# A change to a kernel

A Trainium2 kernel in raw Bass. Each change is traced through the code before it is run; then its result is given, and at the end why.

## The inputs

From the reference program:

~~~python
kernel_name = 'mk_gps_d1_gnn_r8_f2d083'
~~~

The reference program's inputs, by name, type and shape:

~~~text
x: float32 [6250, 256]
src: int32 [100000]
dst: int32 [100000]
edge_type_4: int32 [100000]
L0_gnn_edge_emb: float32 [4, 256]
L0_gnn_Wq: float32 [256, 256]
L0_gnn_bq: float32 [256]
L0_gnn_Wk: float32 [256, 256]
L0_gnn_bk: float32 [256]
L0_gnn_Wv: float32 [256, 256]
L0_gnn_bv: float32 [256]
L0_gnn_Ws: float32 [256, 256]
L0_gnn_bs: float32 [256]
L0_mix_w_qkv: float32 [256, 768]
L0_mix_b_qkv: float32 [768]
L0_mix_norm_g: float32 [256]
L0_mix_norm_b: float32 [256]
L0_mix_w_fc1: float32 [256, 768]
L0_mix_b_fc1: float32 [768]
L0_mix_w_fc2: float32 [768, 256]
L0_mix_b_fc2: float32 [256]
L0_ffn_Wr: float32 [256, 8]
L0_ffn_br: float32 [8]
L0_ffn_W1: float32 [8, 256, 256]
L0_ffn_b1: float32 [8, 256]
L0_ffn_g1: float32 [8, 256]
L0_ffn_be1: float32 [8, 256]
L0_ffn_m1: float32 [8, 256]
L0_ffn_v1: float32 [8, 256]
L0_ffn_W2: float32 [8, 256, 256]
L0_ffn_b2: float32 [8, 256]
L0_ffn_g2: float32 [8, 256]
L0_ffn_be2: float32 [8, 256]
L0_ffn_m2: float32 [8, 256]
L0_ffn_v2: float32 [8, 256]
L0_ffn_Wo: float32 [8, 256, 256]
L0_ffn_bo: float32 [8, 256]
~~~

## The kernel

This version passes the check below. Parts that the changes do not touch are left out, as marked.

~~~python
from contextlib import ExitStack
import concourse.bass as bass
from concourse import mybir
ALU = mybir.AluOpType
ACT = mybir.ActivationFunctionType
AX_X = mybir.AxisListType.X
F32 = mybir.dt.float32
BF16 = mybir.dt.bfloat16
F32R = mybir.dt.float32r
I32 = mybir.dt.int32
U32 = mybir.dt.uint32
P = 128
BIG_NEG = -1.0e30
# ... lines 14 to 16 left out
def gps_layer_kernel(nc, x, src, dst, etype, edge_emb, Wq, bq, Wk, bk, Wv, bv, Ws, bs,
# ... lines 18 to 22 left out
    H, C = 4, 64
# ... lines 24 to 31 left out
    AC = D + H
# ... lines 33 to 54 left out
    HG = G // 2
    NHF = 2 * NGR
    PIECES = 8
    NPOS = NW + HG
    X0 = NPOS * AC - NW * D
    SL = 2 * D + H
    KP = 16
# ... lines 62 to 64 left out
    LOT = (CELLS + 1) * AC
    CH = 8
    CS = CH * HG
    NCH = NHF // CH
    LAG = CH + 3
    WL = H * (CS + 1)
    SHIFT = 3
    U = 2 * KP
    TURNS = NHF // U
    LAST = NHF + LAG + 1
    assert NW % 7 == 0 and NW == NG * TG + 1 and NE == 8 and NHF % CH == 0 and KP % CH == 0 and U % PIECES == 0
    assert TURNS * U // PIECES == NG and (NG + 1) * PIECES + SHIFT < NHF and CS * H <= P
# ... lines 77 to 83 left out
    def row_cells(i):
        return range(AC * cell(i), AC * cell(i) + D), range(AC * cell(i) + D, AC * cell(i) + SL)
    for i in range(CELLS):
        for d in range(1, 2 * CELLS):
            new = range(AC * cell(i + d), AC * cell(i + d) + SL)
# ... lines 89 to 108 left out
    def dense(c, m):
        return m * (U // PIECES) + (c - SHIFT) // PIECES, (c - SHIFT) % PIECES
    FC1 = {3: (0, 1), 4: (2, 3), 5: (4, 5)}
    FC2 = {4: (0,), 5: (1,), 6: (2, 3), 7: (4, 5)}
    with ExitStack() as ctx:
# ... lines 114 to 116 left out
        def sem(name):
            if name not in sems:
                sems[name] = ctx.enter_context(nc.semaphore(name))
            return sems[name]
        nodes = sb("nodes", [P, NPOS * AC], F32)
        ident = sb("ident", [P, P], F32)
        iota_f = sb("iota_f", [P, P], F32)
        ones_row = sb("ones_row", [1, P], F32)
# ... lines 125 to 200 left out
        pen = [mid(f"pen{b}", [CS * H, P + 8], F32) for b in range(2)]
# ... lines 202 to 204 left out
        zeros = mid("zeros", [P, AC], BF16)
        open_f = mid("open_f", [P, H], F32)
        tab_box = mid("tab_box", [P, 3 * (WL + 2)], F32)
        alpha = [mid(f"alpha{b}", [P, CS * H], F32) for b in range(2)]
        ohT = [mid(f"ohT{b}", [P, HG * P], F32) for b in range(2)]
        relq = [mid(f"relq{b}", [P, HG * P], BF16) for b in range(4)]
        segF = mid("segF", [CS * H, P], F32)
        segB = mid("segB", [CS * H, P], F32)
        segD = mid("segD", [CS * H, P], F32)
# ... lines 214 to 234 left out
        FREE = HG * LOT + 2 * HG * P + AC // 2 + H + 3 * (WL + 2)
        assert 2 * WE == 4 * D + AN and 2 * WT <= HELD
        assert FREE <= 4 * WE + 8 * WT and 4 * WE + 9 * WT + 1024 <= FREE + 2 * CS * H + 2 * HG * P + 2 * HG * P
        f_zT = nodes[:, NW * AC:NW * AC + WT]
        assert WT <= (NPOS - NW) * AC
        ps = ctx.enter_context(nc.psum_tensor("ps", [P, 8 * 512], F32))
        wrow, slot_w, base_w = [row_box[32 * i:32 * i + 1, 0:n].bitcast(U32) for i, n in ((1, NSP), (2, NSP), (3, NHF))]
        WE2 = WL + 2
        tab = tab_box[0:1, :]
        links_row = row_box[0:1, 0:2 * WE2]
        run_f = row_box[0:1, 2 * WE2:3 * WE2]
        run_b = row_box[0:1, 3 * WE2:4 * WE2 + 2]
        carry = row_box[0:1, 4 * WE2 + 2:4 * WE2 + 2 + 2 * CS * H]
        open_m = row_box[0:1, 4 * WE2 + 2 + 2 * CS * H:4 * WE2 + 2 + 2 * CS * H + 2 * H]
        assert 4 * WE2 + 2 + 2 * CS * H + 2 * H <= NSP
        def bank(i, a=0, b=512):
# ... lines 251 to 335 left out
        def kvh(i):
            return ring[:, :].rearrange("p (g a) -> p g a", a=LOT)[:, :, AC * cell(i):AC * cell(i) + SL]
# ... lines 338 to 340 left out
        PS_AL = bank(0, AC, AC + P)
        PS_END = [bank(b, AC, AC + CS * H)[0:1, :] for b in (1, 3)]
        PS_ENDS = ps[0:1, 512:512 * 5].rearrange("p (a x) -> p a x", a=2)[:, :, AC:AC + CS * H]
        PS_CAR = bank(0, AC + P, AC + P + 2)
        PS_OPEN = bank(0, AC + P + 4, AC + P + 4 + H)
        PS_EX = bank(2, AC, AC + CS * H)
# ... lines 347 to 374 left out
        def nodes_of(g, n):
            return nodes[:, FSTART[g] * AC:(FSTART[g] + n) * AC].rearrange("p (t a) -> p t a", a=AC)
# ... lines 377 to 383 left out
        def _(sp):
# ... lines 385 to 448 left out
            sp.sem_inc(sem("stored"), CREDIT)
            def landed(t):
                sp.wait_ge(sem(f"tile_moves{t % 4}"), t // 4 * 48 + 48)
                sp.sem_inc(sem("stored"), 1)
# ... lines 453 to 473 left out
            def chunk_load(k, b):
                for h in range(H):
                    sp.dma_start(pen[b][h * CS:(h + 1) * CS, 0:P + 1], penD[ds(k * CS, CS), :]).then_inc(sem(f"chunk_in{b}"), 16)
            def tab_load(k):
                for a in range(3):
                    sp.dma_start(tab[:, WE2 * a + 1:WE2 * a + 1 + WL].rearrange("p (h s) -> p h s", h=H)[:, :, 0:CS],
                                 tabD[a:a + 1, ds(k * CS, CS)].unsqueeze(1).broadcast_to([1, H, CS])).then_inc(sem("tab_in"), 16)
# ... lines 481 to 491 left out
            def step(i, c, m):
# ... lines 493 to 496 left out
                if c % CH == 1 and (not known or i < NHF):
                    k = m * (U // CH) + c // CH
# ... lines 499 to 501 left out
                if c % CH == 4 and (not known or i < NHF):
                    k = m * (U // CH) + c // CH
# ... lines 504 to 508 left out
                if c % KP == 2 and (not known or KP <= i < NHF - KP):
                    b = c // KP
                    for h in range(KVS):
                        s_, seen = kv_seen(i - 3 - h)
                        sp.wait_ge(sem(s_), seen)
# ... lines 514 to 528 left out
            for i in range(NHF):
                step(i, i % U, i // U)
# ... lines 531 to 535 left out
            sp.wait_ge(sem("al_T"), NCH)
# ... lines 537 to 569 left out
        def _(pool):
# ... lines 571 to 574 left out
            pool.memset(ident[:, :], 0.0).then_inc(sem("ident"), 1)
            pool.wait_ge(sem("ident"), 1)
            pool.affine_select(out=ident[:, :], in_=ident[:, :], compare_op=ALU.not_equal, fill=1.0,
                               base=0, pattern=[[-1, P]], channel_multiplier=1).then_inc(sem("ident"), 1)
            pool.memset(ones[:, :], 1.0).then_inc(sem("iotas"), 1)
            pool.memset(ones_row[:, :], 1.0).then_inc(sem("iotas"), 1)
            pool.memset(nodes[:, 0:HG * AC], 0.0).then_inc(sem("acc_zero"), 1)
            pool.memset(links_row[:, :], BIG_NEG).then_inc(sem("acc_zero"), 1)
# ... lines 583 to 589 left out
            def moved(ins):
# ... lines 591 to 593 left out
                pool.sem_inc(sem("sort_seen"), 1)
# ... lines 595 to 616 left out
            _, unsorted = nc.values_load_multi_w_load_instructions(o_flag, engines=(pool.engine,), min_val=0, max_val=1)
# ... lines 618 to 666 left out
            pool.sem_inc(sem("edges_sorted"), 1)
# ... lines 668 to 683 left out
            settled(pool.memset(tabs[1].rearrange("p (k s) -> p k s", s=CS)[:, :, CS - 1:CS], 0.0))
            settled(pool.tensor_copy(tabs[2], joined))
            for t in tabs:
                settled(pool.tensor_scalar(t, t, -BIG_NEG, BIG_NEG, ALU.mult, ALU.add))
# ... lines 688 to 696 left out
            ck = lambda t: t[:, 0:NCH * CS].rearrange("p (k s) -> p k s", s=CS)[:, :, 0]
# ... lines 698 to 702 left out
            pool.sem_inc(sem("marks_made"), 1)
# ... lines 704 to 706 left out
            def gather(i, c, m):
# ... lines 708 to 713 left out
                if i == 2:
                    pool.memset(zeros[:, :], 0.0).then_inc(sem("pass_zero"), 1)
                    pool.memset(tab[:, :], BIG_NEG).then_inc(sem("pass_zero"), 1)
                pool.sem_inc(sem("begun"), 1)
# ... lines 718 to 721 left out
            for i in range(NHF):
                gather(i, i % U, i // U)
        @block.scalar
        def _(act):
            act.wait_ge(sem("ident"), 2)
            act.activation(pick, ident[:, :], ACT.Copy).then_inc(sem("steps_in"), 1)
            act.wait_ge(sem("hist_keys"), 1)
            act.activation(lo_rows, lo_f, ACT.Copy).then_inc(sem("steps_in"), 1)
# ... lines 730 to 744 left out
            act.activation(endF, ps[0:1, 0:NSP], ACT.Copy).then_inc(sem("ends_sb"), 1)
            act.activation(endL, ps[0:1, 1024:1024 + NSP], ACT.Copy).then_inc(sem("ends_sb"), 1)
            act.wait_ge(sem("hist_ps"), done(2 * HI3 - 1))
            act.activation(stepped, bank(4, 0, NK), ACT.Copy).then_inc(sem("ends_sb"), 1)
            act.sem_inc(sem("xs_in"), CREDIT)
            act.wait_ge(sem("w_in"), 224)
            act.activation(w_up, w_gnn, ACT.Copy).then_inc(sem("w_upper"), 1)
            def take_x(t, k):
                act.wait_ge(sem("gram_ps"), reuse(t, 2))
                act.activation(xs[k][:, 0:D], xnode(t), ACT.Copy).then_inc(sem("xs_in"), 1)
# ... lines 755 to 760 left out
            def turned(b):
# ... lines 762 to 765 left out
                act.activation(r4T[b % 2][:, 0:n], bank(2, 0, n)[0:3 * NTYPE, :], ACT.Copy).then_inc(sem("r4T_sb"), 1)
            def upper(b):
# ... lines 768 to 771 left out
                for i in range(NF):
                    last = act.activation(xU[b % 2][:, i * QW:i * QW + n], bank(i, 0, n), ACT.Copy)
# ... lines 774 to 786 left out
            def mix_turned(g, n):
                act.wait_ge(sem("m_T_ps"), g + 1)
                act.activation(halves(m_T[:, :], n), halves(bank(6), n), ACT.Copy).then_inc(sem("m_T_sb"), 1)
# ... lines 790 to 793 left out
                if p == 2:
                    act.wait_ge(sem("m_hT_ps"), g + 1)
                    for i in range(NF):
                        ins = act.activation(m_T[:, i * TG * P:i * TG * P + n * P], bank(6, i * TG * P, i * TG * P + n * P), ACT.Identity,
                                             bias=m_col[:, NF + i:NF + i + 1], scale=m_col[:, i:i + 1])
                    ins.then_inc(sem("m_hT_sb"), 1)
                if p in FC1:
                    for f in FC1[p]:
                        act.wait_ge(sem("fc1_ps"), g * (NM // 2) + (p - 2))
                        act.activation(m_gT[:, f * TG * P:f * TG * P + n * P], bank(6, f % 2 * TG * P, f % 2 * TG * P + n * P), ACT.Gelu,
                                       bias=m_col[:, 2 * NF + f:2 * NF + f + 1]).then_inc(sem("gelu"), 1)
                if p == 7 and nxt:
                    mix_turned(g + 1, nxt)
            def sum_keys(j):
                key = keys[j % 2]
                for g in range(HG):
                    ins = act.activation(key[:, g * P:(g + 1) * P], iota_f[:, :], ACT.Abs, bias=relC[:, ds(j * HG + g, 1)], scale=-1.0)
                ins.then_inc(sem("far_made"), 1)
                act.wait_ge(sem("far_made"), j + 1)
                act.activation(key[:, :], key[:, :], ACT.Relu, bias=1.0, scale=-1.0).then_inc(sem("sum_keys"), 1)
            def spread_weights(k):
                lots = ring[:, :].rearrange("p (g c a) -> p c g a", g=HG, a=AC)
                ex = PS_EX.rearrange("p (h n g) -> p n g h", h=H, g=HG)
                first = 0
                for u in range(1, CH + 1):
                    if u == CH or cell(k * CH + u) < cell(k * CH + u - 1):
                        at = cell(k * CH + first) + 1
                        ins = act.activation(lots[:, at:at + 4 * (u - first - 1) + 1:4, :, D - H:D], ex[:, first:u], ACT.Copy)
                        first = u
                ins.then_inc(sem("a_made"), 1)
            def new_windows(j):
                _, base = nc.values_load_multi_w_load_instructions(base_w[0:1, ds(j, 1)], engines=(act.engine,), min_val=0, max_val=NW - 1)
                act.wait_ge(sem("agg_ps"), j + 1)
                act.activation(nodes[:, ds(base[0] * AC + AC, (HG - 1) * AC)].rearrange("p (s a) -> p s a", s=HG - 1),
                               ps[:, 512:2048].rearrange("p (s a) -> p s a", s=HG - 1)[:, :, 0:AC], ACT.Copy).then_inc(sem("acc_copied"), 1)
            def step(i, c, m):
                known = isinstance(i, int)
                if not known or 0 <= i - LAG < NHF:
                    sum_keys(i - LAG)
                if c % CH == 3 and (not known or i >= LAG and i - LAG < NHF):
                    kk = m * (U // CH) + (c - LAG) // CH
                    act.wait_ge(sem("ex_T"), kk + 1)
                    if not known or i > LAG:
                        act.wait_ge(sem("agg_ps"), i - LAG)
# ... lines 838 to 843 stand in the diff
                    act.activation(open_m[:, 0:H], open_m[:, 0:H], ACT.Exp).then_inc(sem("open_ex"), 1)
                    act.wait_ge(sem("diff_made"), kk + 1)
                    act.activation(segD[:, :], segD[:, :], ACT.Exp).then_inc(sem("ex_made"), 1)
                g, p = dense(c, m)
                if not known or 0 <= g < NG:
                    mix(g, p, TG, 1 if known and g == NG - 1 else TG)
                elif g == NG:
                    mix(g, p, 1, 0)
            act.wait_ge(sem("acc_zero"), 1)
            mix_turned(0, TG)
            for i in range(LAST):
                step(i, i % U, i // U)
            for q in ("f_std", "f_T_sb", "f_exp", "f_wT_sb", "h1_sb", "h2_sb", "h1_up"):
                act.sem_inc(sem(q), CREDIT)
            act.wait_ge(sem("acc_made"), NHF)
            act.wait_ge(sem("e_var"), 1)
            for l in range(2):
                ins = act.activation(e_sc[l], e_sc[l], ACT.Sqrt)
            ins.then_inc(sem("e_std"), 1)
            def first_part(g, b, n, q):
                if q == 1:
                    act.wait_ge(sem("f_var"), done(g))
                    act.activation(f_rs[:, 0:n], f_rs[:, 0:n], ACT.Sqrt).then_inc(sem("f_std"), 1)
                if q == 3:
                    act.wait_ge(sem("f_T_ps"), done(g))
                    for i in range(NF):
                        o = slice(i * QW, i * QW + n * P)
                        act.activation(f_T[b][0][:, o], bank(6 + i, 0, n * P), ACT.Copy)
                        ins = act.activation(f_zT[:, o], bank(6 + i, 0, n * P), ACT.Copy)
                    ins.then_inc(sem("f_T_sb"), 1)
                if q == 5:
                    act.wait_ge(sem("f_sub"), done(g))
                    act.activation(f_lg[:, 0:n * NE], f_lg[:, 0:n * NE], ACT.Exp).then_inc(sem("f_exp"), 1)
                if q == 6:
                    act.wait_ge(sem("f_wT_ps"), done(g))
                    act.activation(f_wT3[:, 0:n * P], bank(6, 0, n * P)[0:3 * NE, :], ACT.Copy).then_inc(sem("f_wT_sb"), 1)
            def layer(l, u, e, n):
                s_ps, s_sb, s_lo = (("l1_ps", "h1_sb", "h1_lo"), ("l2_ps", "h2_sb", "h2_lo"))[l]
                act.wait_ge(sem(s_ps), done(u))
                act.wait_ge(sem(s_lo), reuse(u, 1))
                for m in range(NF):
                    ins = act.activation(f_whole[l][:, m * QW:m * QW + n * P], bank(2 * l + m, 0, n * P), ACT.Relu,
                                         bias=e_sh[l][:, e * NF + m:e * NF + m + 1], scale=e_sc[l][:, e * NF + m:e * NF + m + 1])
                ins.then_inc(sem(s_sb), 1)
                if l == 0:
                    act.wait_ge(sem(s_sb), done(u))
                    act.wait_ge(sem("l2_ps"), reuse(u, 1))
                    act.activation(spread(f_h[l][0], n), spread(f_whole[l], n), ACT.Copy).then_inc(sem("h1_up"), 1)
# ... lines 892 to 900 left out
            def upper(l):
                act.wait_ge(sem(f"layer_in{l}"), 16)
                act.activation(e_upper[l], e_w[l], ACT.Copy).then_inc(sem("e_upper"), 1)
# ... lines 904 to 919 left out
        def _(pe):
            for s in ("qk_ps", "gram_ps", "hist_ps", "f_T_ps", "lg_ps", "f_wT_ps", "bo_ps", "l1_ps", "l2_ps", "l3_ps"):
                pe.sem_inc(sem(s), CREDIT)
            pe.wait_ge(sem("iotas"), 6)
            pe.wait_ge(sem("ident"), 2)
            def turn(rowsrc, first):
                for b in range(NB):
                    last = pe.transpose(bank(first + b // 4, (b % 4) * P, (b % 4 + 1) * P), rowsrc[:, b * P:(b + 1) * P], ident[:, :])
# ... lines 928 to 979 left out
            for i, e in ((0, 0), (1, P - 1)):
                for b in range(NB):
                    last = pe.matmul(ps[0:1, 1024 * i + b * P:1024 * i + (b + 1) * P], keyR[:, b * P + e:b * P + e + 1], ident[:, :], start=True, stop=True)
# ... lines 983 to 995 left out
            pe.matmul(bank(5, 0, NHF + NCH), ones_row[:, :], marks, start=True, stop=True).then_inc(sem("early_ps"), 1)
# ... lines 997 to 1001 left out
            def turn_types(b):
                n = min(QT, NW - b * QT)
                for t in range(n):
                    last = pe.transpose(bank(2, t * P, (t + 1) * P)[0:3 * NTYPE, :],
                                        r4x[:, (b * QT + t) * 3 * NTYPE:(b * QT + t + 1) * 3 * NTYPE].bitcast(F32), ident[:, :])
                last.then_inc(sem("r4T_ps"), 1)
            def turn_x(b):
# ... lines 1009 to 1011 left out
                for i in range(NF):
                    for t in range(n):
                        pe.matmul(bank(i, t * P, (t + 1) * P), xnode(b * QT + t)[:, i * P:(i + 1) * P], ident[:, :],
# ... lines 1015 to 1030 left out
            def attend(r):
                pe.wait_ge(sem("att_sb"), r)
                at = lambda a, n: bank(3, a, a + n)
                if r == 1:
                    for i in range(2):
                        pe.transpose(at(i * P, P)[0:1, :], g_G[:, i, D:D + 1], ident[:, :])
# ... lines 1037 to 1048 left out
                if r == 4:
                    for a in range(2):
                        for i in range(2):
                            last = pe.transpose(at((2 * i + a) * P, P), w_mix[:, a, i * P:(i + 1) * P], ident[:, :])
                if r == 5:
                    for i in range(2):
                        pe.transpose(at(i * P, P), b_mix[:, i * P:(i + 1) * P], ident[:, :])
                    pe.wait_ge(sem("mix_in"), 48)
                    n_ = 2 * NF + NM
                    last = pe.transpose(at(2 * P, n_), a_row[0:n_, :], ident[0:n_, 0:n_])
                if r == 6:
                    pe.wait_ge(sem("a_made_bd"), 1)
                    for i in range(2):
                        last = pe.transpose(at(i * P, P), a_bd[:, i * P:(i + 1) * P], ident[:, :])
# ... lines 1063 to 1086 left out
            def mix_turn(g, n):
# ... lines 1088 to 1090 left out
                for t in range(n):
                    for i in range(NF):
                        last = pe.transpose(bank(6, i * TG * P + t * P, i * TG * P + (t + 1) * P), m_xn[:, t * D + i * P:t * D + (i + 1) * P], ident[:, :])
                last.then_inc(sem("m_T_ps"), 1)
            def mix(g, p, n, nxt):
                if p == 0:
                    pe.wait_ge(sem("m_T_sb"), g + 1)
                    if not isinstance(g, int) or g >= 1:
                        pe.wait_ge(sem("m_out"), g)
                    for t in range(n):
                        for i in range(NF):
                            last = pe.matmul(bank(7, t * D, (t + 1) * D), m_T[:, i * TG * P + t * P:i * TG * P + (t + 1) * P], w_qf[:, i, :], start=(i == 0), stop=(i == 1))
                    last.then_inc(sem("x1_ps"), 1)
                if p == 2:
                    pe.wait_ge(sem("m_z"), g + 1)
                    for t in range(n):
                        for i in range(NF):
                            last = pe.transpose(bank(6, i * TG * P + t * P, i * TG * P + (t + 1) * P), m_xn[:, t * D + i * P:t * D + (i + 1) * P], ident[:, :])
                    last.then_inc(sem("m_hT_ps"), 1)
                if p in FC1:
                    pe.wait_ge(sem("fc_in"), 32)
                    pe.wait_ge(sem("m_hT_sb"), g + 1)
                    if p > 3:
                        pe.wait_ge(sem("gelu"), g * NM + 2 * (p - 3))
                    for f in FC1[p]:
                        for i in range(NF):
                            last = pe.matmul(bank(6, f % 2 * TG * P, f % 2 * TG * P + n * P), w_f1[:, i, f * P:(f + 1) * P], m_T[:, i * TG * P:i * TG * P + n * P], start=(i == 0), stop=(i == 1))
                    last.then_inc(sem("fc1_ps"), 1)
                if p in FC2:
                    pe.wait_ge(sem("gelu"), g * NM + (FC2[p][-1] + 1))
                    pe.wait_ge(sem("m_var"), g + 1)
                    for t in range(n):
                        for f in FC2[p]:
                            last = pe.matmul(bank(7, t * D, (t + 1) * D), m_gT[:, f * TG * P + t * P:f * TG * P + (t + 1) * P], w_f2[:, f, :],
                                             start=(f == 0 and t == 0), stop=(f == NM - 1), skip_group_check=True)
                    if p == 7:
                        last.then_inc(sem("fc2_ps"), 1)
                if p == 7 and nxt:
                    mix_turn(g + 1, nxt)
            IN_RANGE = "the table was held to the range where it was made"
            def windows_of(i):
                return nc.values_load_multi_w_load_instructions(wrow[0:1, ds(i * HG, HG)], engines=(pe.engine,), min_val=0, max_val=NW - 1,
                                                                skip_runtime_bounds_check_because=IN_RANGE)[1]
            def places_of(j):
                return nc.values_load_multi_w_load_instructions(slot_w[0:1, ds(j * HG + 1, HG - 1)], engines=(pe.engine,), min_val=0, max_val=HG - 1,
                                                                skip_runtime_bounds_check_because=IN_RANGE)[1]
            def spread_q(i, c, win):
                pe.wait_ge(sem("ohT_made"), i + 1)
                if not isinstance(i, int) or i >= 1:
                    pe.wait_ge(sem("prod_made"), i)
# ... lines 1141 to 1149 stand in the diff
                    to = ps[:, ds(place[g - 1] * 512, AC)] if g else bank(0, 0, AC)
                    last = pe.matmul(to, keys[j % 2][:, g * P:(g + 1) * P], kvh(j)[:, g, D:SL], start=(g == 0), stop=False, skip_group_check=True)
                last.then_inc(sem("agg_ps"), 1)
# ... lines 1153 to 1158 stand in the diff
                elif g == NG:
# ... lines 1160 to 1198 stand in the diff
            mix_turn(0, TG)
            spread_q(1, 1, windows_of(1))
            for i in range(LAST):
                step(i, i % U, i // U)
            pe.wait_ge(sem("exp_in"), 240)
            pe.wait_ge(sem("acc_made"), NHF)
            pe.wait_ge(sem("acc_copied"), NHF)
            for l in range(2):
                last = pe.transpose(bank(2, l * 80, (l + 1) * 80), e_prow[l][0:80, :], ident[0:80, 0:80])
            last.then_inc(sem("par_turn"), 1)
            def first_part(g, b, n, q):
                if q == 3:
                    pe.wait_ge(sem("f_z_made"), done(g))
                    pe.wait_ge(sem("y_init"), reuse(g, 1))
                    for t in range(n):
                        for i in range(NF):
                            last = pe.transpose(bank(6 + i, t * P, (t + 1) * P), f_z[:, t * D + i * P:t * D + (i + 1) * P], ident[:, :])
                    last.then_inc(sem("f_T_ps"), 1)
                if q == 4:
                    pe.wait_ge(sem("f_T_sb"), done(g))
                    for t in range(n):
                        for i in range(NF):
                            last = pe.matmul(bank(7, t * NE, (t + 1) * NE), f_zT[:, i * QW + t * P:i * QW + (t + 1) * P], e_wr[:, i, :], start=(i == 0), stop=(i == 1))
                    last.then_inc(sem("lg_ps"), 1)
                if q == 6:
                    pe.wait_ge(sem("f_w_made"), done(g))
                    for t in range(n):
                        last = pe.transpose(bank(6, t * P, (t + 1) * P)[0:3 * NE, :], f_w3[:, t * 3 * NE:(t + 1) * 3 * NE].bitcast(F32), ident[:, :])
                    last.then_inc(sem("f_wT_ps"), 1)
                if q == 7:
                    pe.wait_ge(sem("f_wT_sb"), done(g))
                    pe.wait_ge(sem("e_ready"), 3)
                    for t in range(n):
                        last = pe.matmul(ps[:, 6 * 512 + t * D:6 * 512 + (t + 1) * D], f_wT3[:, t * P:(t + 1) * P], e_bo3[:, :], start=True, stop=True)
                    last.then_inc(sem("bo_ps"), 1)
            PASSES = ((0, 0), (0, 1), (1, 0))
            def layer(l, u, e, b, g, n):
                s_ps, s_sb, src_ = (("l1_ps", "h1_sb", f_T[b]), ("l2_ps", "h2_sb", f_h[0]))[l]
                if l == 1:
                    pe.wait_ge(sem("h1_lo"), done(u))
                elif e == 0:
                    pe.wait_ge(sem("f_T_lo"), done(g))
                pe.wait_ge(sem(s_sb), reuse(u, 1))
# ... lines 1242 to 1282 left out
        def _(dve):
            for s in ("oneh", "qk_sb", "f_var", "f_z_made", "f_sub", "f_w_made", "y_init", "y_made", "f_T_lo", "h1_lo", "h2_lo", "h2_up"):
                dve.sem_inc(sem(s), CREDIT)
# ... lines 1286 to 1313 left out
            dve.sem_inc(sem("hist_keys"), 1)
            dve.wait_ge(sem("ident"), 2)
            dve.tensor_copy(swap[:, 0:G], ident[:, 0:G])
            dve.tensor_tensor(swap[:, G:P], ident[:, G:P], ident[:, 0:P - G], ALU.subtract)
            dve.tensor_scalar(fall, iota_f[0:1, :], -1.0, 0.5, ALU.mult, ALU.add)
            dve.memset(ones_b, 1.0).then_inc(sem("steps_in"), 1)
            dve.tensor_tensor(unstep[:, 0:P - 1], ident[:, 0:P - 1], ident[:, 1:P], ALU.subtract)
            link(dve.tensor_tensor(unstep[:, P - 1:P], ident[:, P - 1:P], ident[:, 0:1], ALU.add))
# ... lines 1322 to 1366 left out
            dve.sem_inc(sem("prep_made"), 1)
# ... lines 1368 to 1397 left out
            dve.sem_inc(sem("tables_made"), 1)
# ... lines 1399 to 1403 left out
            dve.tensor_scalar(penA, penA, BIG_NEG, None, ALU.mult).then_inc(sem("tables_made"), 1)
# ... lines 1405 to 1436 left out
            def evacuate(t):
                k, s = t % 2, t % 4
                dve.wait_ge(sem("qk_ps"), done(t))
                dve.scalar_tensor_tensor(out=nodes[:, ds(t * AC + HG * AC, D)], in0=bank(4 + k, 0, D), scalar=1.0 / C ** 0.5, in1=b_gnn[:, 0:D], op0=ALU.mult, op1=ALU.add)
# ... lines 1441 to 1454 left out
            def attended(r):
# ... lines 1456 to 1480 left out
                if r == 7:
                    qf = bank(3).rearrange("p (a d) -> p a d", a=2)
                    for a in range(2):
                        dve.tensor_tensor(w_qf[:, a, a * P:(a + 1) * P], qf[:, a, a * P:(a + 1) * P], ident[:, :], ALU.add)
# ... lines 1485 to 1509 left out
            def chained(name, base):
                state = [0]
                def add(ins):
                    state[0] += 1
                    ins.then_inc(sem(name), 1)
                    dve.wait_ge(sem(name), base + state[0])
                return add, state
            def mix(g, p, n):
                go, state = chained("mchain", g * 6 + {0: 0, 1: 3, 3: 4, 4: 5}.get(p, 6))
                three = lambda t: t[:, 0:n * D].rearrange("p (t d) -> p t d", d=D)
                brow = lambda row: row.unsqueeze(1).broadcast_to([P, n, D])
                if p == 0:
                    dve.wait_ge(sem("x1_ps"), g + 1)
                    go(dve.tensor_tensor(three(m_x1), three(bank(7)), brow(b_qf[:, :]), ALU.add))
                    for t in range(n):
                        ins = dve.bn_stats(m_st[:, t * 6:(t + 1) * 6], m_x1[:, t * D:(t + 1) * D])
                    go(ins)
                    dve.memset(spare[:, 1:2], 0.0)
                    for t in range(n):
                        ins = dve.bn_aggr(m_mv[:, t * 2:(t + 1) * 2], m_st[:, t * 6:(t + 1) * 6])
                    go(ins)
                    dve.tensor_scalar(m_rs[:, 0:n], m_mv[:, 0:2 * n].rearrange("p (t c) -> p c t", c=2)[:, 1, :], EPS, None, ALU.add).then_inc(sem("m_var"), 1)
                if p == 1:
                    dve.wait_ge(sem("m_std"), g + 1)
                    go(dve.reciprocal(m_rs[:, 0:n], m_rs[:, 0:n]))
                    for t in range(n):
                        ins = dve.tensor_scalar(m_xn[:, t * D:(t + 1) * D], m_x1[:, t * D:(t + 1) * D], m_mv[:, 2 * t:2 * t + 1], m_rs[:, t:t + 1], ALU.subtract, ALU.mult)
                    ins.then_inc(sem("m_z"), 1)
                if p == 3:
                    dve.wait_ge(sem("m_sx_in"), g * 16 + 16)
                    go(dve.tensor_tensor(m_sx[:, 0:n * D], m_sx[:, 0:n * D], m_x1[:, 0:n * D], ALU.add))
                if p == 4:
                    go(dve.tensor_tensor(three(m_sx), three(m_sx), brow(b_out[:, :]), ALU.add))
                if p == 7:
                    mix_out(g, n)
            def mix_out(g, n):
                dve.wait_ge(sem("fc2_ps"), g + 1)
                dve.tensor_tensor(m_sx[:, 0:n * D], bank(7, 0, n * D), m_sx[:, 0:n * D], ALU.add).then_inc(sem("m_out"), 1)
            def row_one_hots(i, c, m):
                dve.wait_ge(sem(f"relq_in{c % 4}"), m * (U // 4 * 16) + (c // 4 * 16 + 16))
                if not isinstance(i, int) or i >= 2:
                    dve.wait_ge(sem("qg_ps"), i - 1)
                dve.tensor_scalar(ohT[c % 2][:, :], relq[c % 4][:, :], iota_p[:, 0:1], None, ALU.is_equal).then_inc(sem("ohT_made"), 1)
            def products(i, c, m):
                s_, seen = kv_seen(i)
                dve.wait_ge(sem(s_), seen)
                dve.wait_ge(sem("qg_ps"), i + 1)
                k = kvh(i)[:, :, 0:D]
                dve.tensor_tensor(k, k, ps[:, 2048:3072].rearrange("p (g d) -> p g d", g=HG), ALU.mult).then_inc(sem("prod_made"), 1)
            def scores(i, c, k):
                dve.wait_ge(sem("prod_made"), i + 1)
                if c % CH == 0 and (not isinstance(i, int) or i >= 2 * CH):
                    dve.wait_ge(sem("al_T"), k - 1)
                dve.tensor_reduce(alpha[c // CH % 2][:, :].rearrange("p (h s) -> p s h", h=H)[:, c % CH * HG:(c % CH + 1) * HG, :],
                                  kvh(i)[:, :, 0:D].rearrange("p g (h c) -> p g h c", c=C), AX_X, ALU.add).then_inc(sem("alpha_made"), 1)
# ... lines 1565 to 1584 stand in the diff
                dve.tensor_tensor(grid(carry[:, 0:CS * H], CS), grid(run_f[:, 0:WL], n)[:, :, 0:CS], grid(cp[:, 1:WL + 1], n)[:, :, 0:CS], ALU.add)
                dve.tensor_tensor(grid(carry[:, CS * H:2 * CS * H], CS), grid(run_b[:, 2:WE2], n)[:, :, 0:CS], grid(cp[:, 2:WE2], n)[:, :, 0:CS], ALU.add).then_inc(sem("carry_made"), 1)
                first = grid(X, n)[:, :, 0]
                go(dve.tensor_tensor(open_m[:, H:2 * H], first, grid(run_b[:, 0:WL], n)[:, :, 1], ALU.max))
                if not isinstance(k, int) or k >= 1:
                    dve.wait_ge(sem("open_T"), k)
                go(dve.tensor_tensor(open_m[:, 0:H], first, open_m[:, H:2 * H], ALU.subtract))
                dve.tensor_copy(first, grid(run_f[:, 0:WL], n)[:, :, CS]).then_inc(sem("open_diff"), 1)
            def differences(k, b, go):
                dve.wait_ge(sem("carry_T"), k + 1)
                if not isinstance(k, int) or k >= 1:
                    dve.wait_ge(sem("ex_T"), k)
                go(dve.tensor_tensor_scan(segF[:, :], pen[b][:, 0:P], PS_AL[0:CS * H, :], PS_CAR[0:CS * H, 0:1], ALU.add, ALU.max))
                go(dve.tensor_tensor_scan(segB[:, ::-1], pen[b][:, 1:P + 1][:, ::-1], segF[:, ::-1], PS_CAR[0:CS * H, 1:2], ALU.add, ALU.max))
                dve.tensor_tensor(segD[:, :], PS_AL[0:CS * H, :], segB[:, :], ALU.subtract).then_inc(sem("diff_made"), 1)
            def open_factor(k):
                dve.wait_ge(sem("open_T"), k + 1)
                dve.tensor_scalar(open_f[:, :], PS_OPEN, openC[:, ds(k, 1)], keptC[:, ds(k, 1)], ALU.mult, ALU.add).then_inc(sem("open_f"), 1)
            def weigh(j):
                kv = kvh(j)
                v4 = kv[:, :, D:2 * D].rearrange("p g (h c) -> p g h c", h=H)
                dve.tensor_tensor(v4, v4, kv[:, :, 2 * D:SL].unsqueeze(3).broadcast_to([P, HG, H, C]), ALU.mult).then_inc(sem("oh2_made"), 1)
            def add_up(j, cj, go):
                _, base = nc.values_load_multi_w_load_instructions(base_w[0:1, ds(j, 1)], engines=(dve.engine,), min_val=0, max_val=NW - 1)
                dve.wait_ge(sem("agg_ps"), j + 1)
                if not isinstance(j, int) or j >= 1:
                    dve.wait_ge(sem("acc_copied"), j)
                acc = nodes[:, ds(base[0] * AC, AC)]
                if cj % CH == 0:
                    go(dve.tensor_tensor(acc[:, 0:D].rearrange("p (h c) -> p h c", h=H), acc[:, 0:D].rearrange("p (h c) -> p h c", h=H),
                                         open_f[:, :].unsqueeze(2).broadcast_to([P, H, C]), ALU.mult))
                    go(dve.tensor_tensor(acc[:, D:AC], acc[:, D:AC], open_f[:, :], ALU.mult))
                    dve.tensor_tensor(acc, acc, bank(0, 0, AC), ALU.add).then_inc(sem("acc_made"), 1)
                else:
                    dve.scalar_tensor_tensor(out=acc, in0=acc, scalar=follows[:, ds(j, 1)], in1=bank(0, 0, AC), op0=ALU.mult, op1=ALU.add).then_inc(sem("acc_made"), 1)
            def step(i, c, m):
                known = isinstance(i, int)
                k = lambda d: m * (U // CH) + (c - d) // CH
                if not known or i + 1 < NHF:
                    row_one_hots(i + 1, (c + 1) % U, m + (c + 1) // U)
                if not known or i < NHF:
                    products(i, c, m)
                    scores(i, c, k(0))
# ... lines 1628 to 1648 stand in the diff
                g, p = dense(c, m)
                if not known or 0 <= g < NG:
                    mix(g, p, TG)
                elif g == NG:
                    mix(g, p, 1)
            dve.wait_ge(sem("acc_zero"), 2)
            row_one_hots(0, 0, 0)
            for i in range(LAST):
                step(i, i % U, i // U)
            dve.wait_ge(sem("acc_made"), NHF)
            dve.wait_ge(sem("acc_copied"), NHF)
            dve.wait_ge(sem("par_turn"), 1)
            for l in range(2):
                link(dve.tensor_copy(e_par[l], bank(2, l * 80, (l + 1) * 80)))
                ins = dve.tensor_scalar(e_sc[l], e_par[l][:, 64:80], 0.001, None, ALU.add)
            ins.then_inc(sem("e_var"), 1)
            dve.wait_ge(sem("e_std"), 1)
            for l in range(2):
                pg, pb, pbe, pm = [e_par[l][:, 16 * i:16 * (i + 1)] for i in range(4)]
                link(dve.reciprocal(e_sc[l], e_sc[l]))
                link(dve.tensor_tensor(e_sc[l], e_sc[l], pg, ALU.mult))
                link(dve.tensor_tensor(e_sh[l], pb, pm, ALU.subtract))
                link(dve.tensor_tensor(e_sh[l], e_sh[l], e_sc[l], ALU.mult))
                link(dve.tensor_tensor(e_sh[l], e_sh[l], pbe, ALU.add))
            dve.sem_inc(sem("e_ready"), 1)
            def first_part(g, b, n, q, go):
                av = nodes_of(g, n)
                y = av[:, :, 0:D]
                rows_of = lambda t: t[:, 0:n * D].rearrange("p (t d) -> p t d", d=D)
                l3 = f_lg[:, 0:n * NE].rearrange("p (t e) -> p t e", e=NE)
                if q == 0:
                    go(dve.tensor_scalar(f_rc[:, 0:n * H].rearrange("p (t h) -> p t h", h=H), av[:, :, D:AC], 1e-16, None, ALU.add))
                    go(dve.reciprocal(f_rc[:, 0:n * H], f_rc[:, 0:n * H]))
                    y4 = y.rearrange("p t (h c) -> p t h c", h=H)
                    go(dve.tensor_tensor(y4, y4,
                                         f_rc[:, 0:n * H].rearrange("p (t h) -> p t h", h=H).unsqueeze(3).broadcast_to([P, n, H, C]), ALU.mult))
                    dve.wait_ge(sem("res_in"), g * 16 + 16)
                    go(dve.tensor_tensor(y, y, rows_of(f_res), ALU.add))
                    for t in range(n):
                        ins = dve.bn_stats(f_st[:, t * 6:(t + 1) * 6], y[:, t, :])
                    go(ins)
                    dve.memset(spare[:, 1:2], 0.0)
                    for t in range(n):
                        ins = dve.bn_aggr(f_mv[:, t * 2:(t + 1) * 2], f_st[:, t * 6:(t + 1) * 6])
# ... lines 1693 to 1734 left out
            def experts(g, b, n, nxt):
                go, state = chained("fchain", (g + 1) * 13)
# ... lines 1737 to 1758 left out
            go, _ = chained("fchain", 0)
# ... lines 1760 to 1807 left out
~~~

## The check

Each version is built for the chip and then run in the instruction-level simulator with its race detector on. The run must end, and the outputs must be finite and agree with the reference within bounds. A version can fail by a data race, a semaphore race, a deadlock, NaN or inf, wrong values, a read of memory that it has not written, or a refusal by the build. The simulator fills memory that was never written with NaN and refuses most reads of bytes that still belong to an earlier tile. The race detector takes semaphore waits and drains, with what follows from them, as order. Queue order serves between TensorE's matmuls and transposes, except in the row-tile case below; on another engine it does not order a compute instruction's write after an earlier compute instruction's read, whatever the distance. It also counts as data races, when nothing orders them, two engines on one PSUM bank and 32-partition quadrant, reads included; two matmuls from different row tiles of one tiling mode into one bank and quadrant; and two Pool instructions in which different Q7 cores both read or both write the same 16 partitions, the cores being counted from each operand's start partition. A wait on an engine's compute instruction covers its earlier compute instructions. Most reads of SBUF or PSUM bytes last written under another tensor's name are refused, padding included.

## Change 1, to the kernel above

~~~diff
--- before.py
+++ after.py
@@ -838,6 +838,11 @@
                     spread_weights(kk)
                 if not known or i >= LAG + 1:
                     new_windows(i - (LAG + 1))
+                if c % CH == 1 and CH < i < CH + 1 + NHF:
+                    kk = m * (U // CH) + (c - (CH + 1)) // CH
+                    act.wait_ge(sem("ends_T"), kk + 1)
+                    act.activation(links_row[:, :].rearrange("p (a x) -> p a x", a=2)[:, :, 1:1 + WL].rearrange("p a (h s) -> p a h s", h=H)[:, :, :, 0:CS],
+                                   PS_ENDS.rearrange("p a (h s) -> p a h s", h=H), ACT.Copy).then_inc(sem("links_in"), 1)
                 if c % CH == 2 and (not known or i >= CH + 2 and i - (CH + 2) < NHF):
                     kk = m * (U // CH) + (c - (CH + 2)) // CH
                     act.wait_ge(sem("open_diff"), kk + 1)
@@ -1141,9 +1146,10 @@
                 for g in range(HG):
                     last = pe.matmul(ps[:, 2048 + D * g:2048 + D * (g + 1)], ohT[c % 2][:, g * P:(g + 1) * P], nodes[:, ds(win[g] * AC + HG * AC, D)], start=True, stop=True)
                 last.then_inc(sem("qg_ps"), 1)
-            def gather_up(j, place, width):
+            def clear(width):
                 for g in range(1, HG):
                     pe.matmul(bank(g, 0, width), zeros[:, 0:P], zeros[:, 0:width], start=True, stop=False, skip_group_check=True)
+            def gather_up(j, place):
                 pe.wait_ge(sem("sum_keys"), j + 1)
                 pe.wait_ge(sem("oh2_made"), j + 1)
                 for g in range(HG):
@@ -1153,6 +1159,13 @@
             def step(i, c, m):
                 known = isinstance(i, int)
                 k = lambda d: m * (U // CH) + (c - d) // CH
+                if c % CH == 1 and CH < i < CH + 1 + NHF:
+                    if i > LAG:
+                        pe.wait_ge(sem("acc_copied"), i - LAG)
+                    pe.wait_ge(sem("seg_max"), k(CH + 1) + 1)
+                    pe.sem_inc(sem("begun"), 1)
+                    pe.matmul(PS_END[0], segF[:, P - 1:P], ident[0:CS * H, 0:CS * H], start=True, stop=True)
+                    pe.matmul(PS_END[1], segB[:, 0:1], ident[0:CS * H, 0:CS * H], start=True, stop=True).then_inc(sem("ends_T"), 1)
                 g, p = dense(c, m)
                 if not known or 0 <= g < NG:
                     mix(g, p, TG, 1 if known and g == NG - 1 else TG)
@@ -1160,39 +1173,39 @@
                     mix(g, p, 1, 0)
                 place = places_of(i - LAG) if not known or 0 <= i - LAG < NHF else None
                 win = windows_of(i + 2) if not known or i + 2 < NHF else None
-                if not known or i > LAG:
-                    pe.wait_ge(sem("acc_made"), i - LAG)
+                if i > LAG:
                     pe.wait_ge(sem("acc_copied"), i - LAG)
-                if known and i == LAG:
+                if i == LAG:
                     pe.wait_ge(sem("a_made"), 1)
                     pe.wait_ge(sem("pass_zero"), 1)
-                if c % CH == 3 and (not known or 0 <= i - LAG < NHF):
+                if c % CH == 1 and CH < i < CH + 1 + NHF:
+                    pe.wait_ge(sem("links_in"), k(CH + 1) + 1)
+                if 0 <= i - LAG < NHF:
+                    clear(AC if i == LAG else 4)
+                if i > LAG:
+                    pe.wait_ge(sem("acc_made"), i - LAG)
+                if c % CH == 3 and 0 <= i - LAG < NHF:
                     pe.wait_ge(sem("open_f"), k(LAG) + 1)
-                if c % CH == CH - 1 and (not known or i < NHF):
+                if c % CH == CH - 1 and i < NHF:
                     pe.wait_ge(sem("alpha_made"), i + 1)
-                    if not known or i >= CH:
+                    if i >= CH:
                         pe.wait_ge(sem("diff_made"), k(0))
                     pe.sem_inc(sem("begun"), 1)
                     pe.transpose(PS_AL[0:CS * H, :], alpha[c // CH % 2][:, :], ident[:, :]).then_inc(sem("al_T"), 1)
-                if c % CH == 0 and (not known or i >= CH and i - CH < NHF):
-                    pe.wait_ge(sem("seg_max"), k(CH) + 1)
+                if c % CH == 2 and CH + 2 <= i < CH + 2 + NHF:
+                    pe.wait_ge(sem("open_ex"), k(CH + 2) + 1)
+                    pe.wait_ge(sem("ex_made"), k(CH + 2) + 1)
                     pe.sem_inc(sem("begun"), 1)
-                    pe.matmul(PS_END[0], segF[:, P - 1:P], ident[0:CS * H, 0:CS * H], start=True, stop=True)
-                    pe.matmul(PS_END[1], segB[:, 0:1], ident[0:CS * H, 0:CS * H], start=True, stop=True).then_inc(sem("ends_T"), 1)
-                if c % CH == 1 and (not known or i >= CH + 1 and i - (CH + 1) < NHF):
+                    pe.matmul(PS_OPEN, ones_row[:, :], open_m[:, 0:H], start=True, stop=True).then_inc(sem("open_T"), 1)
+                    pe.transpose(PS_EX, segD[:, :], ident[0:CS * H, 0:CS * H]).then_inc(sem("ex_T"), 1)
+                if 0 <= i - LAG < NHF:
+                    gather_up(i - LAG, place)
+                if c % CH == 1 and CH < i < CH + 1 + NHF:
                     pe.wait_ge(sem("carry_made"), k(CH + 1) + 1)
                     pe.sem_inc(sem("begun"), 1)
                     for a in range(2):
                         last = pe.matmul(PS_CAR[0:CS * H, a:a + 1], carry[:, a * CS * H:(a + 1) * CS * H], ones_row[:, 0:1], start=True, stop=True)
                     last.then_inc(sem("carry_T"), 1)
-                if c % CH == 2 and (not known or i >= CH + 2 and i - (CH + 2) < NHF):
-                    pe.wait_ge(sem("open_ex"), k(CH + 2) + 1)
-                    pe.wait_ge(sem("ex_made"), k(CH + 2) + 1)
-                    pe.sem_inc(sem("begun"), 1)
-                    pe.matmul(PS_OPEN, ones_row[:, :], open_m[:, 0:H], start=True, stop=True).then_inc(sem("open_T"), 1)
-                    pe.transpose(PS_EX, segD[:, :], ident[0:CS * H, 0:CS * H]).then_inc(sem("ex_T"), 1)
-                if not known or 0 <= i - LAG < NHF:
-                    gather_up(i - LAG, place, AC if known and i == LAG else 4)
                 if win:
                     spread_q(i + 2, c + 2, win)
             spread_q(0, 0, windows_of(0))
@@ -1565,20 +1578,18 @@
             def sums_seen(i):
                 if not isinstance(i, int) or i > LAG:
                     dve.wait_ge(sem("agg_ps"), i - LAG)
-            def segment_max(k, b, seen, go):
+            def segment_front(k, b, seen):
                 dve.wait_ge(sem(f"chunk_in{b}"), seen)
                 dve.wait_ge(sem("al_T"), k + 1)
-                go(dve.tensor_tensor_scan(segF[:, :], pen[b][:, 0:P], PS_AL[0:CS * H, :], BIG_NEG, ALU.add, ALU.max))
+                dve.tensor_tensor_scan(segF[:, :], pen[b][:, 0:P], PS_AL[0:CS * H, :], BIG_NEG, ALU.add, ALU.max).then_inc(sem("schain"), 1)
+            def segment_back(k, b):
+                dve.wait_ge(sem("schain"), k * 8 + 1)
                 dve.tensor_tensor_scan(segB[:, ::-1], pen[b][:, 1:P + 1][:, ::-1], segF[:, ::-1], BIG_NEG, ALU.add, ALU.max).then_inc(sem("seg_max"), 1)
             def carries(k, go):
                 X, Y = links_row[:, 0:WL], links_row[:, WE2:WE2 + WL + 1]
                 chF, chB, cp = tab[:, 0:WL], tab[:, WE2:WE2 + WL + 1], tab[:, 2 * WE2:3 * WE2]
                 dve.wait_ge(sem("tab_in"), 48 * (k + 1))
-                dve.wait_ge(sem("ends_T"), k + 1)
-                if k >= 1:
-                    dve.wait_ge(sem("acc_copied"), k * CH + (CH + 1) - LAG)
-                go(dve.tensor_copy(links_row[:, :].rearrange("p (a x) -> p a x", a=2)[:, :, 1:1 + H * (CS + 1)].rearrange("p a (h s) -> p a h s", h=H)[:, :, :, 0:CS],
-                                   PS_ENDS.rearrange("p a (h s) -> p a h s", h=H)))
+                dve.wait_ge(sem("links_in"), k + 1)
                 dve.tensor_tensor_scan(run_f[:, 0:WL], chF, X, BIG_NEG, ALU.add, ALU.max)
                 go(dve.tensor_tensor_scan(run_b[:, 0:WL + 1][:, ::-1], chB[:, ::-1], Y[:, ::-1], BIG_NEG, ALU.add, ALU.max))
                 n = CS + 1
@@ -1628,21 +1639,22 @@
                 ch = lambda d: (c - d) % U // CH
                 if c % CH == 2 and (not known or i >= CH + 2 and i - (CH + 2) < NHF):
                     sums_seen(i)
-                    go, _ = chained("schain", k(CH + 2) * 9 + 5)
+                    go, _ = chained("schain", k(CH + 2) * 8 + 4)
                     differences(k(CH + 2), ch(CH + 2) % 2, go)
                 if not known or 0 <= i - LAG < NHF:
                     if (c - LAG) % CH == 0:
                         dve.wait_ge(sem("a_made"), k(LAG) + 1)
                     weigh(i - LAG)
+                if c % CH == 0 and CH <= i < CH + NHF:
+                    sums_seen(i)
+                    segment_front(k(CH), ch(CH) % 2, (m + (c - CH) // U) * (U // CH // 2 * 64) + (ch(CH) // 2 * 64 + 64))
                 if not known or i - LAG - 1 >= 0:
-                    go, _ = chained("schain", k(LAG + 1) * 9 + 7)
+                    go, _ = chained("schain", k(LAG + 1) * 8 + 6)
                     add_up(i - (LAG + 1), (c - LAG - 1) % U, go)
-                if c % CH == 0 and (not known or i >= CH and i - CH < NHF):
-                    seen = (m + (c - CH) // U) * (U // CH // 2 * 64) + (ch(CH) // 2 * 64 + 64)
-                    go, _ = chained("schain", k(CH) * 9)
-                    segment_max(k(CH), ch(CH) % 2, seen, go)
+                if c % CH == 0 and CH <= i < CH + NHF:
+                    segment_back(k(CH), ch(CH) % 2)
                 if c % CH == 1 and (not known or i >= CH + 1 and i - (CH + 1) < NHF):
-                    go, _ = chained("schain", k(CH + 1) * 9 + 1)
+                    go, _ = chained("schain", k(CH + 1) * 8 + 1)
                     carries(k(CH + 1), go)
                 if c % CH == 3 and (not known or 0 <= i - LAG < NHF):
                     open_factor(k(LAG))
~~~

### Trace

1. Hunks in order.
- ACT step: at c%8==1 waits ends_T, copies PS_ENDS (banks 1 and 3, partition 0) into links_row, increments links_in.
- PE: the zero matmuls on banks 1-3 leave gather_up and become clear(width).
- PE step head: at c%8==1, waits acc_copied and seg_max, then the PS_END matmuls (formerly c%8==0).
- PE step body: acc_copied, links_in, clear, acc_made; then PS_AL, PS_OPEN/PS_EX, gather_up; PS_CAR now follows gather_up.
- DVE helpers: segment_max splits into segment_front and segment_back; carries loses its copy and the ends_T and acc_copied waits, and gains links_in.
- DVE step: segment_front sits before add_up, segment_back after; schain goes from 9 to 8 per chunk.

2. Sizes. ps[:, 512:2048] holds HG-1 banks, so HG=4; D=256, AC=260, CS=32, CS*H=128, WL=132, WE2=134, LAG=11. PS_AL, PS_CAR and PS_OPEN are bank 0 columns 260:388, 388:390 and 392:396; PS_EX is bank 2, PS_END banks 1 and 3, columns 260:388.

3. The new ACT copy. Output is a stride 134, h stride 33, 32 elements, starting at column 1; 1+132 fits in 134. Input is a stride 1024, h stride 32. Three free dims each, fp32, PSUM to SBUF: legal for ScalarE. Bytes written are 33h+1 to 33h+32; DVE's `dve.tensor_copy(first, ...)` writes 33h, so they are disjoint. The X, Y readers of chunk k-1 precede seg_max k+1, which PE waits for before ends_T, which ACT waits for.

4. Is the Pool memset of links_row ordered before this write? ACT itself waits only acc_zero 1. DVE waits acc_zero 2 before its loop, and seg_max, then ends_T, carry that order to ACT. Ordered.

5. schain by count. Old chunk: 1 (front) + 4 (copy, run_b, two open_m) + 2 (differences) + 2 (add_up) = 9. New: 1 + 3 + 2 + 2 = 8, with bases +0, +1, +4, +6. segment_back waits 8k+1, which only the front scan completes after add_up of chunk k-1 brought it to 8k. Chunk 0: front at step 8 gives 1, carries at 9 gives 4, differences at 10 gives 6, add_up(0) at step 12 gives 8. Chunk 1's front at 16 gives 9. Matches.

6. First trips. i=8: DVE front waits al_T 1 (PE step 7), back raises seg_max to 1. i=9: PE has k(9)=0, waits seg_max 1, writes PS_END, ends_T 1; ACT copies, links_in 1; PE waits links_in 1, no clear since i<11; DVE carries, carry_made 1; PE writes PS_CAR. i=10: DVE differences waits carry_T 1, ACT exps, PE PS_OPEN and PS_EX. i=11: ACT waits ex_T 1, a_made 1; PE clears 260 columns, waits open_f 1, gathers.

7. Middle trip i=17. PE waits acc_copied 6, from new_windows(5) in ACT step 17, which needs agg_ps 6 from PE step 16. ACT reaches it before the ends_T wait, so there is no cycle. PE then needs seg_max 2 (DVE step 16). ACT copies, PE clears, waits acc_made 6 (add_up(5), DVE step 17, before carries), sum_keys 7 and oh2_made 7 (both earlier in step 17), gathers, then waits carry_made 2. carries needs links_in 2 only, besides tab_in and open_T 1. spread_q(19) needs prod_made 19, products(18) in DVE step 18, ahead of its carry_T wait in differences. No cycle.

8. Trip i=18. PE waits acc_made 7, then open_ex and ex_made before gathering. DVE differences precedes add_up(6), which asks agg_ps 7, from PE step 17. ACT's diff_made 2 comes from DVE step 18. It moves on.

9. Last trip. i=NHF+1 has m=TURNS, c=17, k(9)=NCH-1; i=NHF+9 is excluded by `i < CH + 1 + NHF`. PE, ACT and DVE agree. i=NHF gives the last front.

10. Does segment_front's read of bank 0 meet a PE write? At i=16 it follows sums_seen, agg_ps 5, which is PE step 15's gather, after PS_AL. PE step 16 writes only banks 1-3 and mix's banks until `pe.wait_ge(sem("acc_made"), i - LAG)`; add_up(4) is later on DVE than the front scan, so the wait covers it. At i=8 PE's next bank 0 write, PS_CAR, is behind seg_max 1. The removed seg_max wait before the c%8==0 gather is thus replaced.

11. PS_CAR after gather_up: agg_ps is already raised, so can DVE's next add_up read bank 0 under it? Step c%8==2 runs differences first, with `dve.wait_ge(sem("carry_T"), k + 1)`, ahead of add_up. No DVE bank 0 read sits between. ACT new_windows reads banks 1-3 only. Its start flag clears bits, not data, and bank 0's accumulation is finished.

12. clear now runs before acc_made. DVE reads none of banks 1-3. ACT does: new_windows is covered by acc_copied, and spread_weights (bank 2, c%8==3) is earlier than new_windows(i-12) in the same ACT step, hence covered; at i=11 a_made 1 covers it. PS_ENDS' read is covered by links_in. PS_END's own write over banks 1, 3 follows acc_copied.

13. Bits in bank 2: clear, then the PS_EX transpose, then gather with start=False. By the Trainium skill's PSUM accumulation rules, start clears bits over the bank, and an unset bit means overwrite. Columns 4:260 are unset either way; columns 0:4 either overwrite or add to the zero stored there. PS_EX lies in 260:388, outside the gather's range. PS_END comes before clear. Values hold.

14. DVE hazards. segment_front overwrites segF, whose last DVE reader was a chained scan already waited for. segment_back overwrites segB, last read by the diff_made instruction; its schain wait is on a later DVE instruction and covers it. PE's reads of segF and segB end before carry_T, which precedes differences' rewrites. Dropping ends_T from carries leaves no reader open.

15. Row tiles: PS_CAR and PS_OPEN have K=1 on partition 0, others K=128, so no two row tiles of one mode share a bank. SP's waits for pen and tab loads are left out; their DVE signals (carry_made, diff_made) still exist with the same counts.

16. Weighing: no fault was found. The riskiest new access is PS_CAR's write to bank 0 after agg_ps was raised; differences' carry_T wait ahead of add_up closes it. Next is segment_front's read, closed by PE's acc_made wait. The forecast is that this version passes, with the unseen SP waits as the remaining doubt.

Verdict before the run: it passes the check (chance of passing: 87 in 100).

### Result

The version passed the check. It also gave the right result on a Trainium2 chip.

## Why change 1 passed

A near version failed with a data race:

~~~text
PsumBankConflict: PSUM bank conflict (core 0): PE WRITE(ps) and the earlier DVE READ(ps) both use PSUM bank 0, partitions 0-31, and nothing orders them: the earlier instruction is DVE instruction #654 and engine PE is only synchronized with DVE instructions through #653.
[cut]
~~~

From that version to this one:

~~~diff
--- before.py
+++ after.py
@@ -1579,8 +1579,10 @@
                 if not isinstance(i, int) or i > LAG:
                     dve.wait_ge(sem("agg_ps"), i - LAG)
-            def segment_max(k, b, seen, go):
+            def segment_front(k, b, seen):
                 dve.wait_ge(sem(f"chunk_in{b}"), seen)
                 dve.wait_ge(sem("al_T"), k + 1)
-                go(dve.tensor_tensor_scan(segF[:, :], pen[b][:, 0:P], PS_AL[0:CS * H, :], BIG_NEG, ALU.add, ALU.max))
+                dve.tensor_tensor_scan(segF[:, :], pen[b][:, 0:P], PS_AL[0:CS * H, :], BIG_NEG, ALU.add, ALU.max).then_inc(sem("schain"), 1)
+            def segment_back(k, b):
+                dve.wait_ge(sem("schain"), k * 8 + 1)
                 dve.tensor_tensor_scan(segB[:, ::-1], pen[b][:, 1:P + 1][:, ::-1], segF[:, ::-1], BIG_NEG, ALU.add, ALU.max).then_inc(sem("seg_max"), 1)
             def carries(k, go):
@@ -1644,11 +1646,12 @@
                         dve.wait_ge(sem("a_made"), k(LAG) + 1)
                     weigh(i - LAG)
+                if c % CH == 0 and CH <= i < CH + NHF:
+                    sums_seen(i)
+                    segment_front(k(CH), ch(CH) % 2, (m + (c - CH) // U) * (U // CH // 2 * 64) + (ch(CH) // 2 * 64 + 64))
                 if not known or i - LAG - 1 >= 0:
                     go, _ = chained("schain", k(LAG + 1) * 8 + 6)
                     add_up(i - (LAG + 1), (c - LAG - 1) % U, go)
-                if c % CH == 0 and (not known or i >= CH and i - CH < NHF):
-                    seen = (m + (c - CH) // U) * (U // CH // 2 * 64) + (ch(CH) // 2 * 64 + 64)
-                    go, _ = chained("schain", k(CH) * 8)
-                    segment_max(k(CH), ch(CH) % 2, seen, go)
+                if c % CH == 0 and CH <= i < CH + NHF:
+                    segment_back(k(CH), ch(CH) % 2)
                 if c % CH == 1 and (not known or i >= CH + 1 and i - (CH + 1) < NHF):
                     go, _ = chained("schain", k(CH + 1) * 8 + 1)
~~~

The weak point is bank 0 at `c % CH == 0`. Before the change, PE waited for `seg_max` ahead of that step's gather, which ordered the scan of `PS_AL` before the gather's write to bank 0. The change moves that wait to `c % CH == 1`. At i=16 the only DVE completion that holds back PE's bank 0 write, and that could cover the scan, is `pe.wait_ge(sem("acc_made"), i - LAG)`, value 5, raised by `add_up(4)`. The call `segment_front(k(CH), ...)` stands before `add_up`, so the wait on `add_up(4)` covers the front scan too. `segment_back` reads no PSUM and may follow.

The near version keeps both scans in `segment_max`, after `add_up`. The bank 0 read then comes after the instruction that PE waits for. The message fits: PE is synchronized through #653, while the read is #654. Likely #653 is `add_up(4)`, #654 the first scan of `segF`, and the PE write the `g == 0` matmul of `gather_up(5)`; the message does not name them.

The deciding rule is the check's: a wait on an engine's compute instruction covers its earlier compute instructions, and two engines on one bank and quadrant must be ordered. The Trainium skill's PSUM page calls such a collision a hardware error. The near version on a chip: not run.

The trace in hindsight. The forecast was right. Step 10 decided it: it asks whether the front scan meets a PE write, and closes this with `acc_made` 5 and the scan's place before `add_up(4)`. Its counts hold on recount: `schain` 9 before and 8 after, bases 0, 1, 4 and 6, `agg_ps` 5 from PE step 15. Step 16 ranks `PS_CAR` above the front scan; the near version's run shows the scan's position to be the tight one. Step 15 rests on SP's left-out waits for the `pen` and `tab` loads; the pass settles that doubt for the simulator, and the chip gave the right result as well.

To carry over. When a wait that ordered a PSUM read before another engine's write is moved later, find the wait that still precedes the write and check that it follows, directly or through other engines' waits, from a compute instruction or a drain of the reading engine and that the read is issued no later than that instruction.
